# A change to a kernel

A Trainium2 kernel in raw Bass. Each change is traced through the code before it is run; then its result is given, and at the end why.

## The kernel

This version passes the check below. Parts that the changes do not touch are left out, as marked.

~~~python
from contextlib import ExitStack
import numpy as np
import concourse.bass as bass
from concourse import mybir
F32 = mybir.dt.float32
F32R = mybir.dt.float32r
BF16 = mybir.dt.bfloat16
I32 = mybir.dt.int32
U16 = mybir.dt.uint16
U32 = mybir.dt.uint32
ALU = mybir.AluOpType
ACT = mybir.ActivationFunctionType
AX = mybir.AxisListType
P = 128
BATCH, SEQ, DIM = 2, 512, 512
TILES = BATCH * SEQ // P
QT = SEQ // P
KT = DIM // P
# ... lines 19 to 26 left out
class Names:
# ... lines 28 to 30 left out
    def sb(self, name, shape, dt=F32):
        return self.ctx.enter_context(self.nc.sbuf_tensor(f"{self.prefix}_{name}", shape, dt))
    def early(self, name, shape, dt=F32):
        with self.nc.sbuf_tensor(f"{self.prefix}_{name}", shape, dt) as buffer:
            return buffer
    def ps(self, name, shape, dt=F32):
        return self.ctx.enter_context(self.nc.psum_tensor(f"{self.prefix}_{name}", shape, dt))
    def sem(self, name):
        self.sems.append(self.nc.alloc_semaphore(f"{self.prefix}_{name}"))
        return self.sems[-1]
# ... lines 41 to 43 left out
def load_block(nc, m, d):
    with ExitStack() as ctx:
        n = Names(nc, ctx, "load")
        loaded = n.sem("loaded")
        block = ctx.enter_context(nc.Block())
        @block.sync
        def _(sp):
# ... lines 51 to 53 left out
            sp.dma_start(m.mask[:, :, :].bitcast(U16), d["mask"]).then_inc(loaded, 16)
            sp.wait_ge(loaded, 64)
def layernorm_block(nc, m, prefix):
    with ExitStack() as ctx:
# ... lines 58 to 65 left out
        s_stats, s_aggr, s_var, s_std, s_rstd = [n.sem(k) for k in ("stats", "aggr", "var", "std", "rstd")]
        s_xn, s_turned, s_hi, s_lo = [n.sem(k) for k in ("xn", "turned", "hi", "lo")]
# ... lines 68 to 110 left out
def store_block(nc, m, d):
    with ExitStack() as ctx:
        n = Names(nc, ctx, "store")
        stored = n.sem("stored")
# ... lines 115 to 119 left out
def ffn0_block(nc, m, d, prefix):
# ... lines 121 to 124 left out
    with ExitStack() as ctx:
# ... lines 126 to 145 left out
        s_load, s_gate, s_ga, s_delta, s_merged, s_hi, s_lo = [
            n.sem(k) for k in ("load", "gate", "ga", "delta", "merged", "hi", "lo")]
        s_bias, s_y, s_x = [n.sem(k) for k in ("bias", "y", "x")]
# ... lines 149 to 163 left out
        def _(dve):
# ... lines 165 to 177 left out
            then(dve.tensor_scalar(used[:, :], count[:, :], 2.0, None, ALU.is_ge))
# ... lines 179 to 224 left out
def ffn1_block(nc, m, d, prefix):
# ... lines 226 to 229 left out
    with ExitStack() as ctx:
# ... lines 231 to 255 left out
        s_load, s_whi, s_wlo, s_proj, s_h, s_r, s_ratio, s_hw, s_turned, s_thi, s_tlo, s_bias, s_y, s_x = [
            n.sem(k) for k in ("load", "whi", "wlo", "proj", "h", "route", "ratio", "hw", "turned", "thi", "tlo",
# ... lines 258 to 390 left out
class Units:
    def __init__(self, n, per_turn, fills, together, vdim, causal=True, sum_in_v=False,
                 probs=None, o_sb=None, probsT_odd=None, score_banks=2):
        self.per_turn, self.fills, self.together, self.vdim = per_turn, fills, together, vdim
        self.causal, self.sum_in_v = causal, sum_in_v
        self.per_batch = QT * together
        self.batches = per_turn // self.per_batch
        self.scores = [n.ps(f"scores{i}", [P, SEQ]) for i in range(score_banks)]
# ... lines 399 to 406 left out
        self.probs = n.sb("probs", [P, 4, SEQ]) if probs is None else probs
        if together == 1:
            self.probsT = n.sb("probsT", [P, 4, QT, P])
        else:
            shape = [P, QT, together, QT, P]
            self.probsT = [n.sb("probsT", shape), n.sb("probsT_odd", shape) if probsT_odd is None else probsT_odd]
        self.s_scores, self.s_max, self.s_exp, self.s_recip, self.s_turned = [
            n.sem(k) for k in ("scores", "max", "exp", "recip", "turned")]
        self.s_scaled = [n.sem("scaled_even"), n.sem("scaled_odd")]
        self.s_copied = [n.sem("copied_even"), n.sem("copied_odd")]
        self.s_pv, self.s_fill, self.s_hi, self.s_lo = [n.sem(k) for k in ("pv", "fill", "outhi", "outlo")]
# ... lines 418 to 420 left out
    def dve_start(self, dve):
        for s in (self.s_max, self.s_recip, self.s_scaled[0], self.s_copied[0], self.s_lo):
            dve.sem_inc(s, HEAD)
    def act_start(self, act):
        for s in (self.s_exp, self.s_copied[1], self.s_hi):
# ... lines 426 to 428 left out
    def keys(self, qt):
        return qt + 1 if self.causal else QT
    def wait_scores_bank(self, pe, i, u):
        pe.wait_ge(self.s_exp, done(i * self.per_turn + u - len(self.scores)))
    def score(self, pe, m, i, u, qt, q, k_of, mask, mask_by):
# ... lines 434 to 437 left out
        pe.matmul(s[:, qt * P:width], mask_by, mask, start=False, stop=False)
# ... lines 439 to 441 left out
    def turn(self, pe, m, i, u, qt):
        if self.sum_in_v:
            pe.wait_ge(self.s_exp, done(i * self.per_turn + u))
# ... lines 445 to 447 left out
        for k in range(self.keys(qt)):
            last = pe.transpose(self.turned[u % 2][:, k, :], self.probs[:, u % 4, k * P:(k + 1) * P], m.ident[:, :])
        last.then_inc(self.s_turned, 1)
    def times_v(self, pe, i, u, qt, fill, v_of):
# ... lines 452 to 454 left out
        for k in range(self.keys(qt)):
            last = pe.matmul(self.out[fill % len(self.out)][:, qt, :], v_of(k), self.probsT[:, u % 4, k, :], start=k == 0,
# ... lines 457 to 461 left out
    def times_v_together(self, pe, i, h, fill, v_of):
        self.wait_probs(pe, i, h)
        pe.wait_ge(self.s_lo, done(i * self.fills + fill - len(self.out)))
        for k in range(QT):
            first = k if self.causal else 0
            for e in range(self.together):
                last = pe.matmul(self.out[fill % len(self.out)][e * self.vdim:(e + 1) * self.vdim, first:QT, :].rearrange(
                    "v t q -> v (t q)"), v_of(e, k), self.probsT[h % 2][:, k, e, first:QT, :].rearrange(
# ... lines 470 to 476 left out
    def maximum(self, dve, i, u, qt):
        dve.wait_ge(self.s_scores, done(i * self.per_turn + u))
        dve.wait_ge(self.s_exp, done(i * self.per_turn + u - 4))
        dve.tensor_reduce(self.negmax[:, u % 4:u % 4 + 1], self.scores[u % len(self.scores)][:, 0:self.keys(qt) * P],
                          AX.X, ALU.max, negate=True).then_inc(self.s_max, 1)
    def invert(self, dve, i, u):
        dve.wait_ge(self.s_exp, done(i * self.per_turn + u))
        dve.reciprocal(self.recip[:, u % 4:u % 4 + 1], self.sum[:, u % 4:u % 4 + 1]).then_inc(self.s_recip, 1)
    def scale(self, eng, i, u, qt):
        eng.wait_ge(self.s_recip, done(i * self.per_turn + u))
        p = self.probs[:, u % 4, 0:self.keys(qt) * P]
# ... lines 488 to 496 left out
    def slot(self, u, qt):
        if self.together == 1:
            return self.probsT[:, u % 4, 0:self.keys(qt), :]
        return self.probsT[u // self.per_batch % 2][:, 0:self.keys(qt), u % self.together, qt, :]
# ... lines 501 to 518 left out
    def exponential(self, act, i, u, qt):
        act.wait_ge(self.s_max, done(i * self.per_turn + u))
# ... lines 521 to 523 left out
        act.activation(self.probs[:, u % 4, 0:width], self.scores[u % len(self.scores)][:, 0:width], ACT.Exp,
                       bias=self.negmax[:, u % 4:u % 4 + 1], **into).then_inc(self.s_exp, 1)
# ... lines 526 to 528 left out
class TwoPassUnits(Units):
    def __init__(self, n, fills, together, vdim, probsT_odd):
        self.fills, self.together, self.vdim, self.causal = fills, together, vdim, False
        self.by_query = [n.ps(f"by_query{i}", [P, SEQ]) for i in range(2)]
        self.by_key = [n.ps(f"by_key{i}", [P, SEQ]) for i in range(2)]
# ... lines 534 to 538 left out
        self.shifted = n.sb("shifted", [P, BATCH, QT, P], F32R)
        self.probsT = [n.sb("probsT", [P, QT, together, QT, P]), probsT_odd]
        self.s_scores, self.s_max, self.s_maxT, self.s_shifted, self.s_by_key, self.s_exp = [
            n.sem(k) for k in ("scores", "max", "maxT", "shifted", "by_key", "exp")]
        self.s_fill, self.s_lo, self.s_recip = [n.sem(k) for k in ("fill", "outlo", "recip")]
    def pe_start(self, pe):
        for s in (self.s_scores, self.s_maxT, self.s_by_key, self.s_fill):
            pe.sem_inc(s, HEAD)
    def dve_start(self, dve):
        for s in (self.s_max, self.s_shifted, self.s_lo, self.s_recip):
            dve.sem_inc(s, HEAD)
    def act_start(self, act):
        act.sem_inc(self.s_exp, HEAD)
    def of(self, i, b, u):
        return i * (BATCH * QT * self.together) + (b * (QT * self.together) + u)
    def score(self, pe, i, b, u, queries, keys):
        pe.wait_ge(self.s_max, done(self.of(i, b, u - 2)))
        pe.matmul(self.by_query[u % 2][:, :], queries, keys, start=True, stop=True).then_inc(self.s_scores, 1)
    def transpose_maxima(self, pe, m, i, b):
        pe.wait_ge(self.s_max, done(self.of(i, b, QT * self.together - 1)))
# ... lines 559 to 562 left out
    def score_by_key(self, pe, i, b, u, keys, rows):
        if u == 0:
            pe.wait_ge(self.s_shifted, done(i * BATCH + b))
        pe.wait_ge(self.s_exp, done(self.of(i, b, u - 2)))
        pe.matmul(self.by_key[u % 2][:, :], keys, self.shifted[rows, b, :, :].rearrange("p t q -> p (t q)"),
                  start=True, stop=True).then_inc(self.s_by_key, 1)
    def wait_probs(self, pe, i, b):
        pe.wait_ge(self.s_exp, done(self.of(i, b, QT * self.together - 1)))
    def maximum(self, dve, i, b, u, column):
        dve.wait_ge(self.s_scores, done(self.of(i, b, u)))
        dve.tensor_reduce(self.negmax[:, b, u // self.together, column:column + 1], self.by_query[u % 2][:, :],
                          AX.X, ALU.max, negate=True).then_inc(self.s_max, 1)
    def shift(self, dve, i, b, queries):
        dve.wait_ge(self.s_maxT, done(i * BATCH + b))
        dve.tensor_tensor(self.shifted[:, b, :, :].rearrange("p t q -> p (t q)"),
                          self.maxT[:, :, :].rearrange("p t q -> p (t q)"), queries.bitcast(F32),
                          ALU.add).then_inc(self.s_shifted, 1)
    def exponential(self, act, i, b, u, fill):
        act.wait_ge(self.s_by_key, done(self.of(i, b, u)))
        act.wait_ge(self.s_fill, done(i * self.fills + fill - self.fills))
        act.activation(self.probsT[b][:, u // self.together, u % self.together, :, :].rearrange("p t q -> p (t q)"),
                       self.by_key[u % 2][:, :], ACT.Exp).then_inc(self.s_exp, 1)
def project_block(nc, m, d, prefix, w_name, bias_name):
    with ExitStack() as ctx:
# ... lines 587 to 592 left out
        s_load, s_whi, s_wlo, s_turned, s_hi, s_lo, s_bias, s_y, s_x = [
            n.sem(k) for k in ("load", "whi", "wlo", "turned", "hi", "lo", "bias", "y", "x")]
# ... lines 595 to 647 left out
def attn0a_block(nc, m, d, prefix):
    QLAT, KVLAT, HD = 12, 4, 16
    ROWS = 3 * KVLAT
    MAX_ROW = ROWS
    TURNS, PER = HEADS // 4, 4 * QT
    N = BATCH * SEQ
    G = 4
    FILL = {s: n for n, s in enumerate([("O", 0), ("T", 0), ("O", 1), ("T", 1)])}
    with ExitStack() as ctx:
# ... lines 657 to 677 left out
        proj = [n.ps(f"proj{i}", [P, SEQ]) for i in range(2)]
        s_load, s_ones, s_hi, s_lo, s_lat, s_latev, s_kmix, s_vps, s_v = [
            n.sem(k) for k in ("load", "ones", "hi", "lo", "lat", "latev", "kmix", "vps", "vready")]
        s_now, s_vnow, s_qps, s_qhi, s_qlo, s_q = [n.sem(k) for k in ("now", "vnow", "qps", "qhi", "qlo", "q")]
# ... lines 682 to 708 left out
        def _(act):
# ... lines 710 to 713 left out
            for g in range(4):
                act.wait_ge(s_lat, g + 1)
                act.activation(lat[:, g // 2, bass.ts(g % 2, SEQ)], proj[g % 2][:, :], ACT.Identity,
# ... lines 717 to 724 left out
            def split_queries(i):
                for b in range(BATCH):
                    act.wait_ge(s_qps, 2 * i + (b + 1 + HEAD))
                    act.wait_ge(s_q, 2 * i + (b - 1 + HEAD))
                    act.activation(part_hi[:, bass.ts(b, SEQ)], proj[b][:, :], ACT.Copy, scale=0.5).then_inc(s_qhi, 1)
                    act.activation(part_sel[:, bass.ts(b, SEQ)], proj[b][:, :], ACT.Copy,
# ... lines 731 to 742 left out
        def _(dve):
# ... lines 744 to 765 left out
            def split_queries(i):
                for b in range(BATCH):
                    dve.wait_ge(s_qhi, 4 * i + (2 * b + 2 + HEAD))
                    dve.wait_ge(s_q, 2 * i + (b - 1 + HEAD))
                    dve.scalar_tensor_tensor(part_lo[:, bass.ts(b, SEQ)], proj[b][:, :], 0.5,
                                             part_hi[:, bass.ts(b, SEQ)].bitcast(F32),
                                             ALU.mult, ALU.subtract).then_inc(s_qlo, 1)
            def mix_queries(i, b):
                dve.wait_ge(c.s_shifted, done(i * BATCH + b - 2))
                dve.wait_ge(s_qlo, 2 * i + (b + 1 + HEAD))
                dve.scalar_tensor_tensor(queries[:, bass.ts(b, SEQ)], part_lo[:, bass.ts(b, SEQ)],
                                         row_kind[:, 3:4], part_sel[:, bass.ts(b, SEQ)].bitcast(F32),
# ... lines 778 to 782 left out
            def turn(i, first, last):
                for b in range(BATCH):
                    before = (i - 1, 1) if b == 0 else (i, 0)
                    after = (i, 1) if b == 0 else (i + 1, 0)
                    c.shift(dve, i, b, queries[:, bass.ts(b, SEQ)])
# ... lines 788 to 813 left out
        def _(pe):
            pe.wait_ge(s_lo, 1)
            for g in range(4):
                if g >= 2:
                    pe.wait_ge(s_latev, g - 1)
                for k in range(KT):
                    last = mm3(pe, proj[g % 2][:, :], pair(down_hi, down_lo, slice(None), k, bass.ts(g // 2, P)),
                               pair(m.xnT_hi, m.xnT_lo, slice(None), k, bass.ts(g % 2, SEQ)),
# ... lines 822 to 834 left out
            def project_queries(i):
                pe.wait_ge(s_now, 2 * i + (2 + HEAD))
                for b in range(BATCH):
                    pe.wait_ge(s_q, 2 * i + (b - 1 + HEAD))
                    mm3(pe, proj[b][:, :], (wqk_now_hi[:, :], wqk_now_lo[:, :]),
                        pair(lat_hi, lat_lo, slice(0, QLAT + 1), bass.ts(b, SEQ)), start=True, stop=True)\
                        .then_inc(s_qps, 1)
            def scores(i, b, u):
                qt, j = divmod(u, G)
                rows = slice(32 * j, 32 * j + ROWS)
                if u == 0:
                    pe.wait_ge(s_q, 2 * i + (b + 1 + HEAD))
                c.score(pe, i, b, u, queries[rows, bass.ts(b * QT + qt, P)], keys[rows, bass.ts(b, SEQ)])
            def scores_by_key(i, b, u):
                kt, j = divmod(u, G)
                rows = slice(32 * j, 32 * j + MAX_ROW + 1)
                c.score_by_key(pe, i, b, u, keys[rows, bass.ts(b * QT + kt, P)], rows)
# ... lines 852 to 881 left out
def attn0b_block(nc, m, d, prefix):
    G = HEADS // 8
# ... lines 884 to 886 left out
    TURNS, PER = 8, BATCH * G * QT
    STEPS = [("W", k) for k in range(KT)] + [("B", t) for t in range(6)] + [("K", 0), ("B", 6), ("B", 7)]
    STEPS += [("C", 0), ("C", 1), ("K", 1)]
    for t in range(2, TILES):
        STEPS += [("C", t), ("Q", t - 2)]
    STEPS += [("Q", TILES - 2), ("Q", TILES - 1)]
    PROJ = {s: n for n, s in enumerate([s for s in STEPS if s[0] in "WBC"] + [("E", t) for t in range(TILES)])}
# ... lines 894 to 896 left out
    FILL = {s: n for n, s in enumerate([s for s in STEPS if s[0] in "KQ"] + [("O", h) for h in range(BATCH * G)])}
    units = [(b, j, qt) for b in range(BATCH) for j in range(G) for qt in range(QT)]
    LAG = 4
    with ExitStack() as ctx:
# ... lines 901 to 920 left out
        s_down, s_tables, s_small, s_big, s_dhi, s_dlo = [
            n.sem(k) for k in ("down", "tables", "small_in", "big_in", "down_hi", "down_lo")]
        s_shi, s_slo, s_bhi, s_blo = [n.sem(k) for k in ("small_hi", "small_lo", "big_hi", "big_lo")]
        s_proj, s_projfree, s_projhi, s_rope, s_added = [
            n.sem(k) for k in ("proj", "projfree", "projhi", "rope", "added")]
        block = ctx.enter_context(nc.Block())
        NP = len(PROJ)
        def bank(kind, t):
# ... lines 929 to 958 left out
        def _(pool):
# ... lines 960 to 963 left out
            def prepare(i):
                for kind, t in STEPS:
# ... lines 966 to 1001 left out
        def output(eng, i, h, high):
            b, j = divmod(h, G)
            f = FILL["O", h]
            view = lambda x: x[:, j, bass.ts(b, SEQ)].rearrange("p (t q) -> p t q", q=P)
# ... lines 1006 to 1010 left out
        def _(act):
# ... lines 1012 to 1014 left out
            def prepare(i):
                for kind, t in STEPS:
# ... lines 1017 to 1022 left out
                    elif kind == "K":
                        c.hi(act, i, FILL[kind, t], kT_hi[:, bass.ts(t, SEQ)].rearrange("p (t q) -> p t q", q=P),
# ... lines 1025 to 1053 left out
        def _(dve):
# ... lines 1055 to 1077 left out
            def prepare(i):
                for kind, t in STEPS:
# ... lines 1080 to 1089 left out
                    elif kind == "K":
                        view = lambda x: x[:, bass.ts(t, SEQ)].rearrange("p (t q) -> p t q", q=P)
# ... lines 1092 to 1095 left out
            def add_output(i, t):
                f = PROJ["E", t]
                dve.wait_ge(s_proj, i * NP + (f + 1))
                dve.tensor_tensor(m.x[:, t, :], m.x[:, t, :], proj[bank("E", t)][:, :], ALU.add).then_inc(s_projfree, 1)
# ... lines 1100 to 1120 left out
        def _(pe):
            pe.wait_ge(s_dlo, 1)
            c.pe_start(pe)
            def project(i, kind, t, width, lhs, rhs, n_k):
                f = PROJ[kind, t]
                projection_taken(i, f - 1 if kind == "E" and t < QT - 1 else f - 2)
                for k in range(n_k):
                    last = mm3(pe, proj[bank(kind, t)][:, 0:width], lhs(k), rhs(k), start=k == 0, stop=k == n_k - 1)
# ... lines 1129 to 1136 left out
            def prepare(i):
                for kind, t in STEPS:
# ... lines 1139 to 1174 left out
            def turn(i):
                prepare(i)
                for s in range(PER + 5):
                    if s < PER:
# ... lines 1179 to 1181 left out
                        c.score(pe, m, i, s, qt,
                                pair(qT_hi, qT_lo, slice(None), j, bass.ts(b * QT + qt, P)),
                                lambda w: pair(kT_hi, kT_lo, slice(None), bass.ds(b * SEQ, w)),
                                m.mask[:, 0, :], m.ident16[:, :])
# ... lines 1186 to 1197 left out
def attn1a_block(nc, m, d, prefix):
    G, TURNS = 4, HEADS // 4
# ... lines 1200 to 1204 left out
    STEPS = [("W", 0), ("W", 1), ("C", 0), ("C", 1)]
    for t in range(2, TILES):
        STEPS += [("C", t), ("Q", t - 2)] + ([("G", t - 3)] if t in (3, 4) else [])
    STEPS += [("Q", TILES - 2), ("Q", TILES - 1)]
    PROJ = {s: n for n, s in enumerate([s for s in STEPS if s[0] != "Q"] + [("E", t) for t in range(TILES)])}
# ... lines 1210 to 1217 left out
    with ExitStack() as ctx:
# ... lines 1219 to 1240 left out
        s_wa, s_tables, s_wahi, s_walo, s_a, s_acopy, s_sq, s_ms, s_rms, s_rrms, s_ln, s_krot, s_kadd, s_lat, s_lhi, \
            s_llo = [n.sem(k) for k in ("wa", "tables", "wahi", "walo", "a", "acopy", "sq", "ms", "rms", "rrms",
                                        "ln", "krot", "kadd", "lat", "lhi", "llo")]
        s_in, s_rhi, s_rlo, s_proj, s_projhi, s_free, s_rope, s_added = [
            n.sem(k) for k in ("in", "rhi", "rlo", "proj", "projhi", "free", "rope", "added")]
# ... lines 1246 to 1249 left out
        def bank(kind, t):
# ... lines 1251 to 1288 left out
        def out_view(x, h):
            b, pr = divmod(h, 2)
            return x[:, 2 * pr, bass.ts(b, SEQ)].rearrange("p (t q) -> p t q", q=P)
        @block.scalar
        def _(act):
# ... lines 1294 to 1311 left out
            def split_rotary(i):
                act.wait_ge(s_in, i * (16 * IN) + 16 * IN)
                for k, rows in ((0, P), (1, Q2)):
                    act.activation(wq_hi[0:rows, k, :, LAT:HD], wr_in[0:rows, k, :, :], ACT.Copy,
                                   scale=q_norm[0:rows, k:k + 1]).then_inc(s_rhi, 1)
            with act.Fori(0, TURNS) as i:
                split_rotary(i)
                for kind, t in STEPS:
# ... lines 1320 to 1322 left out
                    if kind == "W":
                        rows = (P, Q2)[t]
                        act.activation(wq_hi[0:rows, t, :, 0:LAT], proj[f % 2][0:rows, 0:G * LAT].rearrange(
                            "p (g x) -> p g x", g=G), ACT.Copy, scale=q_norm[0:rows, t:t + 1]).then_inc(s_projhi, 1)
# ... lines 1327 to 1344 left out
        def _(dve):
# ... lines 1346 to 1392 left out
            def add_output(i, t):
                f = PROJ["E", t]
                dve.wait_ge(s_proj, i * NP + (f + 1))
                dve.tensor_tensor(m.x[:, t, :], m.x[:, t, :], proj[bank("E", t)][:, :], ALU.add).then_inc(s_free, 1)
            with dve.Fori(0, TURNS) as i:
                dve.wait_ge(s_rhi, 2 * i + 2)
                for k, rows in ((0, P), (1, Q2)):
                    dve.scalar_tensor_tensor(wq_lo[0:rows, k, :, LAT:HD], wr_in[0:rows, k, :, :],
                                             q_norm[0:rows, k:k + 1], wq_hi[0:rows, k, :, LAT:HD].bitcast(F32),
                                             ALU.mult, ALU.subtract).then_inc(s_rlo, 1)
                for kind, t in STEPS:
# ... lines 1404 to 1408 left out
                    else:
                        f = PROJ[kind, t]
                        dve.wait_ge(s_projhi, i * len(ACTS) + (ACTS[kind, t] + 1))
                        if kind == "W":
                            rows = (P, Q2)[t]
                            dve.scalar_tensor_tensor(
                                wq_lo[0:rows, t, :, 0:LAT],
                                proj[f % 2][0:rows, 0:G * LAT].rearrange("p (g x) -> p g x", g=G),
                                q_norm[0:rows, t:t + 1], wq_hi[0:rows, t, :, 0:LAT].bitcast(F32),
# ... lines 1418 to 1440 left out
        def _(pe):
# ... lines 1442 to 1466 left out
            def project(i, kind, t, rows):
                f = PROJ[kind, t]
                bank_taken(i, f - 1 if kind == "E" and t < QT - 1 else f - 2)
                for k, (lhs, rhs) in enumerate(rows):
                    last = mm3(pe, proj[bank(kind, t)][:, :], lhs, rhs, start=k == 0, stop=k == len(rows) - 1)
# ... lines 1472 to 1477 left out
            with pe.Fori(0, TURNS) as i:
                pe.wait_ge(s_in, i * (16 * IN) + 16 * IN)
                for kind, t in STEPS:
                    if kind == "W":
                        f = PROJ[kind, t]
                        bank_taken(i, f - 2)
                        rows = (P, Q2)[t]
                        for j in range(G):
                            last = pe.matmul(proj[f % 2][0:rows, j * LAT:(j + 1) * LAT],
                                             wn_in[:, j, t * P:t * P + rows], wk_in[:, j, :], start=True, stop=True)
# ... lines 1488 to 1495 left out
                    elif kind == "C":
# ... lines 1497 to 1499 left out
                        project(i, kind, t, [
                            (pair(latT_hi, latT_lo, slice(0, rows), k, bass.ts(t, P)),
                             (wq_hi[0:rows, k, :, :].rearrange("p g x -> p (g x)"),
                              wq_lo[0:rows, k, :, :].rearrange("p g x -> p (g x)")))
                            for k, rows in ((0, P), (1, Q2))])
                    else:
                        f = FILL[kind, t]
                        pe.wait_ge(c.s_lo, done(i * c.fills + f - 2))
                        pe.wait_ge(s_projhi, i * len(ACTS) + (ACTS["C", t] + 1))
                        pe.wait_ge(s_added, done(i * TILES + t))
                        for r in range(G):
                            last = pe.transpose(c.out[f % 2][:, r, :], q_tok[:, t % 2, r, :], m.ident[:, :])
                        last.then_inc(c.s_fill, 1)
                for s in range(PER + 6):
                    if s < PER:
                        b, j, qt = units[s]
                        if s == 0:
                            pe.wait_ge(c.s_lo, done(i * c.fills + FILL["Q", TILES - 1]))
                        c.score(pe, m, i, s, qt, pair(qT_hi, qT_lo, slice(None), j, bass.ts(b * QT + qt, P)),
                                lambda w: pair(latT_hi, latT_lo, slice(None), 2, bass.ds(b * SEQ, w)),
                                m.mask[:, 0, :], m.ident16[:, :])
                    if 3 <= s < PER + 3:
                        c.turn(pe, m, i, s - 3, units[s - 3][2])
                    if s >= 13 and (s - 13) % 8 == 0:
                        h = (s - 13) // 8
                        c.times_v_together(pe, i, h, FILL["O", h],
                                           lambda e, k: lat_tok[:, h // 2 * QT + k, QLORA:QLORA + LAT])
                    if s >= 26 and (s - 26) % 3 == 0 and (s - 26) // 3 < QT - 1:
                        project_output(i, (s - 26) // 3)
                for t in range(QT - 1, TILES):
                    project_output(i, t)
def attn1b_block(nc, m, d, prefix):
    G, TURNS, HD = 4, HEADS // 4, 16
    PAIRS, ROWS = 2, 64
    USED = 3 * HD
    STEPS = TURNS * BATCH
    THIRDS = 3
    GROUPS = [(3, 0), (2, 0), (3, 1), (2, 1), (1, None), (0, None)]
    BY_KEY = [(0, (0,)), (0, (1,)), (0, (2,)), (0, (3,)), (1, (0,)), (1, (1,)), (1, (2,)), (1, (3,)),
              (2, (0, 2)), (2, (1, 3)), (3, (0, 2)), (3, (1, 3))]
    NG, NU = len(GROUPS), len(BY_KEY)
    EXP_OF_KT = [4, 8, 10, 12]
    fills = [(kind, 0, p) for p in range(PAIRS) for kind in "KQ"]
    for step in range(STEPS + 1):
        if step >= 1:
            fills += [("M", step - 1, p) for p in range(PAIRS)]
        if step + 1 < STEPS:
            fills += [(kind, step + 1, p) for p in range(PAIRS) for kind in "KQ"]
    FILL = {f: at + 1 for at, f in enumerate(fills)}
    with ExitStack() as ctx:
        n = Names(nc, ctx, prefix)
        with ExitStack() as first:
            take_sb = lambda name, shape, dt=F32: first.enter_context(nc.sbuf_tensor(f"{prefix}_{name}", shape, dt))
            w_in = take_sb("w_in", [P, KT, DIM])
            w_hi, w_lo = take_sb("w_hi", [P, KT, DIM], F32R), take_sb("w_lo", [P, KT, DIM], F32R)
            raw = take_sb("raw", [P, 2, DIM])
            part_a, part_b = take_sb("part_a", [P, 2, DIM]), take_sb("part_b", [P, 2, DIM])
            bias = take_sb("bias", [P, THIRDS * DIM])
        probsT_even = n.sb("probsT", [P, QT, G, QT, P])
        shifted = n.sb("shifted", [P, 2, PAIRS, SEQ], F32R)
        o_sb = n.sb("o_sb", [P, 2, QT, P])
        probsT = [probsT_even, m.probsT_odd]
        cos_sin = n.sb("cos_sin", [P, 2, QT, 3, HD // 2])
        ident408 = n.sb("ident408", [P, P], BF16)
        k_tok, v_tok = n.sb("k_tok", [P, TILES, DIM]), n.sb("v_tok", [P, TILES, DIM])
        k_parts = n.sb("k_parts", [P, 2, QT, G, ROWS])
        q_parts = n.sb("q_parts", [P, 2, QT, G, ROWS])
        v_now = n.sb("v_now", [P, 2, QT, G, 2 * HD])
        k_mix = n.sb("k_mix", [P, 3, PAIRS, SEQ], F32R)
        q_mix = n.sb("q_mix", [P, 2, PAIRS, SEQ], F32R)
        negmax = n.sb("negmax", [P, 2, PAIRS, QT, 2, ROWS])
        recip = n.sb("recip", [P, 2, QT, G])
        by_query = [n.ps(f"by_query{i}", [P, 2, SEQ]) for i in range(2)]
        by_key = [n.ps(f"by_key{i}", [P, SEQ]) for i in range(2)]
        aux, out = n.ps("aux", [P, QT, P]), n.ps("out", [P, QT, P])
        proj = [by_query[0][:, 0, :], by_query[1][:, 0, :]]
        s_load, s_w, s_whi, s_wlo, s_proj, s_raw, s_rope, s_tok, s_zero = [
# ... lines 1577 to 1583 stand in the diff
            return bass.ts(step // BATCH, G * HD)
        def tiles(step):
            b = step % BATCH
            return slice(b * QT, (b + 1) * QT)
        def heads(x):
            return x.rearrange("p t (g x) -> p t g x", g=G)
        @block.sync
        def _(sp):
            for dst, name in ((cos_sin[:, :, :, :, :], "c1_cos_sin"), (ident408[:, :].bitcast(U16), "ident408")):
                sp.dma_start(dst, d[name]).then_inc(s_load, 16)
            sp.dma_start(bias[:, :], d["c1_bias"].partition_broadcast(P)).then_inc(s_load, 16)
            for third in range(THIRDS):
                if third:
                    sp.wait_ge(s_wlo, third)
                sp.dma_start(w_in[:, :, :], d["c1_w"][third].rearrange("(k p) o -> p k o", p=P)).then_inc(s_w, 16)
        @block.gpsimd
        def _(pool):
            pool.memset(v_now[:, :, :, :, HD:2 * HD], 0.0).then_inc(s_zero, 1)
            pool.memset(k_parts[:, :, :, :, USED:ROWS], 0.0).then_inc(s_zero, 1)
            pool.memset(q_parts[:, :, :, :, USED:ROWS], 0.0).then_inc(s_zero, 1)
            pool.memset(negmax[:, :, :, :, :, :], 0.0).then_inc(s_zero, 1)
            pool.wait_ge(s_zero, 4)
            pool.memset(v_now[:, :, :, :, HD:HD + 1], 1.0).then_inc(s_zero, 1)
            pool.memset(k_parts[:, :, :, :, USED:USED + 1], 1.0).then_inc(s_zero, 1)
            for n_rot in range(2 * TILES):
                third, t = divmod(n_rot, TILES)
                into = (m.tok, k_tok)[third]
                pool.wait_ge(s_rope, 3 * n_rot + 3)
# ... lines 1612 to 1618 stand in the diff
                pool.tensor_tensor(k[:, :, :, 2 * HD:USED], heads(k_tok[:, tiles(step), columns(step)]),
                                   k[:, :, :, 0:HD], ALU.subtract).then_inc(s_kparts, 1)
                pool.wait_ge(s_qhi, step + 1)
                pool.tensor_tensor(q[:, :, :, HD:2 * HD], heads(m.tok[:, tiles(step), columns(step)]),
                                   q[:, :, :, 0:HD], ALU.subtract).then_inc(s_qparts, 1)
                pool.tensor_copy(q[:, :, :, 2 * HD:USED], q[:, :, :, 0:HD]).then_inc(s_qparts, 1)
                if step == 0:
                    pool.wait_ge(s_raw, THIRDS * TILES)
                if step >= 2:
# ... lines 1628 to 1633 stand in the diff
                act.wait_ge(s_w, 16 * (third + 1))
                if third:
                    act.wait_ge(s_proj, TILES * third)
                act.activation(w_hi[:, :, :], w_in[:, :, :], ACT.Copy).then_inc(s_whi, 1)
            def split_keys(step):
                if step >= 2:
                    act.wait_ge(s_aux, FILL["K", step - 2, 1])
                act.activation(k_parts[:, step % 2, :, :, 0:HD].bitcast(F32R),
                               heads(k_tok[:, tiles(step), columns(step)]), ACT.Copy).then_inc(s_khi, 1)
            def split_queries(step):
                if step >= 2:
                    act.wait_ge(s_aux, FILL["Q", step - 2, 1])
                act.activation(q_parts[:, step % 2, :, :, 0:HD].bitcast(F32R),
                               heads(m.tok[:, tiles(step), columns(step)]), ACT.Copy).then_inc(s_qhi, 1)
            def take_keys(step, p):
                act.wait_ge(s_aux, FILL["K", step, p])
                if step >= 3:
                    act.wait_ge(s_by_key, NU * (step - 2))
                act.activation(k_mix[:, step % 3, p, :], aux[:, :, :].rearrange("p t q -> p (t q)"),
                               ACT.Copy).then_inc(s_kmix, 1)
            def exponential(step, u):
                kt, js = BY_KEY[u]
                width = (QT - kt) * P
                act.wait_ge(s_by_key, NU * step + u + 1)
                if u == 0 and step >= 2:
                    act.wait_ge(s_pv, QT * (step - 1))
                into = probsT[step % 2][:, kt, js[0]:js[-1] + 1:2, kt:QT, :].rearrange("p g t q -> p g (t q)")
                act.activation(into, by_key[u % 2][:, 0:len(js) * width].rearrange("p (g x) -> p g x", x=width),
                               ACT.Exp).then_inc(s_exp, 1)
            def output(step):
                act.wait_ge(s_pv, QT * (step + 1))
                if step >= 2:
                    act.wait_ge(s_turned, step - 1)
                act.activation(o_sb[:, step % 2, :, :], out[:, :, :], ACT.Copy).then_inc(s_osb, 1)
            act.wait_ge(s_tok, 2 * TILES)
            for step in range(2):
                split_keys(step)
                split_queries(step)
            for p in range(PAIRS):
                take_keys(0, p)
            for step in range(STEPS + 2):
                for g in range(NG):
                    if g == 0 and 2 <= step:
                        exponential(step - 2, NU - 2)
                        exponential(step - 2, NU - 1)
                    if g >= 1 and 1 <= step <= STEPS:
                        exponential(step - 1, 2 * g - 2)
                        exponential(step - 1, 2 * g - 1)
                    if g in (2, 4) and step + 1 < STEPS:
                        take_keys(step + 1, g // 2 - 1)
                    if g == 2 and 2 <= step:
                        output(step - 2)
                    if g == 3 and step + 2 < STEPS:
                        split_keys(step + 2)
                    if g == 5 and step + 2 < STEPS:
                        split_queries(step + 2)
        @block.vector
        def _(dve):
            dve.wait_ge(s_load, 48)
            def split_weights(third):
                dve.wait_ge(s_whi, third + 1)
                dve.tensor_tensor(w_lo[:, :, :], w_in[:, :, :], w_hi[:, :, :].bitcast(F32),
                                  ALU.subtract).then_inc(s_wlo, 1)
            def take(step):
                third, t = divmod(step, TILES)
                dve.wait_ge(s_proj, step + 1)
                into = v_tok[:, t, :] if third == 2 else raw[:, step % 2, :]
                dve.tensor_tensor(into, proj[step % 2], bias[:, bass.ts(third, DIM)], ALU.add).then_inc(s_raw, 1)
                if third == 2:
                    return
                if step >= 2:
# ... lines 1705 to 1724 left out
            def maximum(step, g):
                qt, p = GROUPS[g]
                width = (qt + 1) * P
                scores = by_query[g % 2]
                dve.wait_ge(s_by_query, NG * step + g + 1)
                if g == 0 and step >= 2:
                    dve.wait_ge(s_aux, FILL["M", step - 2, 1])
                if p is None:
                    dve.tensor_reduce(negmax[:, step % 2, :, qt, :, USED].rearrange("p a e -> p e a"),
                                      scores[:, :, 0:2 * width].rearrange("p e (a x) -> p e a x", a=PAIRS),
                                      AX.X, ALU.max, negate=True).then_inc(s_max, 1)
                else:
                    dve.tensor_reduce(negmax[:, step % 2, p, qt, :, USED], scores[:, :, 0:width],
                                      AX.X, ALU.max, negate=True).then_inc(s_max, 1)
            def shift(step, p):
                dve.wait_ge(s_aux, FILL["M", step, p])
                if step >= 2:
                    dve.wait_ge(s_by_key, NU * (step - 1))
                dve.tensor_tensor(shifted[:, step % 2, p, :], aux[:, :, :].rearrange("p t q -> p (t q)"),
# ... lines 1744 to 1755 left out
            for step in range(STEPS + 2):
                for g in range(NG):
                    if step < STEPS:
                        maximum(step, g)
                    if g < 2 and 1 <= step <= STEPS:
                        shift(step - 1, g)
                    if g in (3, 5) and step + 1 < STEPS:
                        take_queries(step + 1, (g - 3) // 2)
                    if g == 4 and step >= 2:
                        to_tokens(step - 2)
        @block.tensor
        def _(pe):
            for step in range(THIRDS * TILES):
                third, t = divmod(step, TILES)
                if t == 0:
                    pe.wait_ge(s_wlo, third + 1)
                if step >= 2:
                    pe.wait_ge(s_raw, step - 1)
                for k in range(KT):
                    last = mm3(pe, proj[step % 2], pair(m.xnT_hi, m.xnT_lo, slice(None), k, bass.ts(t, P)),
                               pair(w_hi, w_lo, slice(None), k), start=k == 0, stop=k == KT - 1)
                last.then_inc(s_proj, 1)
            pe.wait_ge(s_raw, THIRDS * TILES)
            pe.wait_ge(s_zero, 6)
            mask = m.mask[:, 1, :]
            def aux_free(fill):
                at = FILL[fill] - 2
                if at < 0:
                    return
                kind, step, p = fills[at]
                taken = {"K": s_kmix, "Q": s_qmix, "M": s_shifted}[kind]
                pe.wait_ge(taken, PAIRS * step + p + 1)
            def turn_parts(kind, step, p):
                parts = k_parts if kind == "K" else q_parts
                pe.wait_ge(s_kparts if kind == "K" else s_qparts, 2 * step + 2)
                aux_free((kind, step, p))
                for r in range(QT):
                    last = pe.transpose(aux[:, r, :], parts[:, step % 2, r, 2 * p:2 * p + 2, :].rearrange(
                        "p g x -> p (g x)"), m.ident[:, :])
                last.then_inc(s_aux, 1)
            def turn_maxima(step, p):
                pe.wait_ge(s_max, NG * (step + 1))
                aux_free(("M", step, p))
                for qt in range(QT):
                    last = pe.transpose(aux[:, qt, :], negmax[:, step % 2, p, qt, :, :].rearrange("p e x -> p (e x)"),
                                        m.ident[:, :])
                last.then_inc(s_aux, 1)
            def scores(step, g):
                qt, p = GROUPS[g]
                width = (qt + 1) * P
                if NG * step + g >= 2:
                    pe.wait_ge(s_max, NG * step + g - 1)
                if g in (0, 2):
                    pe.wait_ge(s_kmix, PAIRS * step + g // 2 + 1)
                    pe.wait_ge(s_qmix, PAIRS * step + g // 2 + 1)
                for a in range(PAIRS) if p is None else (p,):
                    at = a * width if p is None else 0
                    for e in range(2):
                        rows = slice(ROWS * e, ROWS * (e + 1))
                        pe.matmul(by_query[g % 2][:, e, at:at + width], q_mix[rows, step % 2, a, bass.ts(qt, P)],
                                  k_mix[rows, step % 3, a, 0:width], start=True, stop=False)
                    for e in range(2):
                        last = pe.matmul(by_query[g % 2][:, e, at + qt * P:at + width], ident408[:, :], mask,
                                         start=False, stop=True)
                last.then_inc(s_by_query, 1)
            def scores_by_key(step, u):
                kt, js = BY_KEY[u]
                width = (QT - kt) * P
                if NU * step + u >= 2:
                    pe.wait_ge(s_exp, NU * step + u - 1)
                if u in (0, 2):
                    pe.wait_ge(s_shifted, PAIRS * step + u // 2 + 1)
                for i, j in enumerate(js):
# ... lines 1829 to 1840 stand in the diff
                        pe.wait_ge(s_out, step)
                for j in range(G):
                    last = pe.matmul(out[2 * HD * j:2 * HD * (j + 1), kt:QT, :].rearrange("v t q -> v (t q)"),
                                     v_now[:, step % 2, kt, j, :],
                                     probsT[step % 2][:, kt, j, kt:QT, :].rearrange("p t q -> p (t q)"),
                                     start=kt == 0, stop=kt == QT - 1)
                last.then_inc(s_pv, 1)
            def back_to_tokens(step):
                pe.wait_ge(s_osb, step + 1)
                for qt in range(QT):
                    last = pe.transpose(out[:, qt, :], o_sb[:, step % 2, qt, :], m.ident[:, :])
                last.then_inc(s_turned, 1)
            for p in range(PAIRS):
                for kind in "KQ":
                    turn_parts(kind, 0, p)
            for step in range(STEPS + 2):
                for g in range(NG):
                    if step < STEPS:
                        scores(step, g)
                    if g == 0 and step >= 2:
                        scores_by_key(step - 2, NU - 2)
                        scores_by_key(step - 2, NU - 1)
                        times_v(step - 2, 1)
                        times_v(step - 2, 2)
                    if g < 2 and 1 <= step <= STEPS:
                        turn_maxima(step - 1, g)
                    if g >= 1 and 1 <= step <= STEPS:
                        scores_by_key(step - 1, 2 * g - 2)
                        scores_by_key(step - 1, 2 * g - 1)
                    if g >= 2 and step + 1 < STEPS:
                        turn_parts("KQ"[g % 2], step + 1, g // 2 - 1)
                    if g == 1 and step >= 2:
                        times_v(step - 2, 3)
                    if g == 3 and step >= 2:
                        back_to_tokens(step - 2)
                    if g == 5 and 1 <= step <= STEPS:
                        times_v(step - 1, 0)
def lay_out_attention(o, a):
    t = np.transpose
    kv, q = a["L0_attn_a_Wkv_d"], a["L0_attn_a_Wq_d"]
    rows = np.zeros((DIM, 4, 32), np.float32)
    rows[:, :, 0:12] = np.tile(kv, 3)[:, None, :]
    both = np.zeros((DIM, P), np.float32)
    both[:, 0:12], both[:, 32:36] = q, kv
    o["a0_down"] = np.concatenate([rows.reshape(DIM, P), both], 1)
    bias = np.zeros((P, 2), np.float32)
    bias.reshape(4, 32, 2)[:, 0:12, 0] = np.tile(a["L0_attn_a_bkv_d"], 3)
    bias.reshape(4, 32, 2)[:, 12, 0] = 1.0
    bias[0:12, 1], bias[12, 1], bias[32:36, 1] = a["L0_attn_a_bq_d"], 1.0, a["L0_attn_a_bkv_d"]
    o["a0_down_bias"] = bias
    wqk = np.concatenate([a["L0_attn_a_W_qk"], a["L0_attn_a_b_qk"][None]], 0).reshape(13, 8, 4, 1, 4)
    spread = np.zeros((13, 8, 4, 8, 4), np.float32)
    spread[:, :, :, 0:3, :] = wqk
    o["a0_wqk"] = spread.reshape(13, 8 * P)
    o["a0_wv"], o["a0_bv"] = a["L0_attn_a_Wv_u"], a["L0_attn_a_bv_u"]
    o["a0_wo"], o["a0_bo"] = a["L0_attn_a_Wo"], a["L0_attn_a_bo"]
    order = np.concatenate([np.arange(0, 32), np.arange(64, 96), np.arange(32, 64), np.arange(96, 128)])
    o["b0_down"] = a["L0_attn_b_Wdk"]
    upk = t(a["L0_attn_b_Wupk"].reshape(8, 64, DIM), (0, 2, 1))
    upv = t(a["L0_attn_b_Wupv"].reshape(8, 128, DIM), (0, 2, 1))
    o["b0_up"] = np.concatenate([upk, upv], 2)
    o["b0_rot"] = t(a["L0_attn_b_Wkr"].reshape(8, 64, DIM), (0, 2, 1))
    wq = a["L0_attn_b_Wq"].reshape(8, 4, 128, DIM)[:, :, order]
    o["b0_q"] = t(wq.reshape(8, DIM, DIM), (0, 2, 1))
    o["b0_o"] = t(a["L0_attn_b_Wo"]).reshape(8, DIM, DIM)
    turned = np.concatenate([np.arange(0, 64, 2), np.arange(1, 64, 2)])
    kva = a["L1_attn_a_wkv_a"]
    o["b1_down"] = t(np.concatenate([a["L1_attn_a_wq_a"], kva[0:64], kva[64:128][turned]], 0))
    norm = np.zeros((2, P), np.float32)
    norm.reshape(-1)[0:192] = a["L1_attn_a_q_norm_w"]
    o["b1_q_norm"], o["b1_kv_norm"] = t(norm), a["L1_attn_a_kv_norm_w"]
# ... lines 1912 to 1920 left out
def attn1b(nc, m, d, prefix):
    with nc.sbuf_tensor(f"{prefix}_tok", [P, TILES, DIM], F32) as m.tok:
        attn1b_block(nc, m, d, prefix)
        project_block(nc, m, d, prefix + "o", "c1_wo", "c1_bo")
def attn0a(nc, m, d, prefix):
    with nc.sbuf_tensor(f"{prefix}_tok", [P, TILES, DIM], F32) as m.tok:
# ... lines 1927 to 1933 left out
def build(nc, d):
    with ExitStack() as ctx:
        m = Model()
        m.x = ctx.enter_context(nc.sbuf_tensor("x_resident", [P, TILES, DIM], F32))
        with nc.sbuf_tensor("xnT", [P, 2, KT, TILES * P], F32R) as xnT:
            m.xnT_hi, m.xnT_lo = xnT[:, 0], xnT[:, 1]
        m.probsT_odd = ctx.enter_context(nc.sbuf_tensor("probsT_odd", [P, QT, 4, QT, P], F32))
        m.ident = ctx.enter_context(nc.sbuf_tensor("ident_f32", [P, P], F32))
        m.ident16 = ctx.enter_context(nc.sbuf_tensor("ident_bf16", [P, P], BF16))
        m.mask = ctx.enter_context(nc.sbuf_tensor("mask_bf16", [P, 2, P], BF16))
# ... lines 1944 to 1948 left out
def shape_constants():
# ... lines 1950 to 1954 left out
    c["mask"] = bf16(np.stack([later * np.float32(-1e30), later * np.float32(-163.0)], 1))
# ... lines 1956 to 1960 left out
    ang = np.outer(np.arange(SEQ, dtype=np.float32), inv)
# ... lines 1962 to 1968 left out
    ang = np.outer(np.arange(SEQ, dtype=np.float32), freq)
# ... lines 1970 to 1974 left out
    ang = np.arange(SEQ, dtype=np.float32)[:, None] * (1.0 / 10000.0 ** (np.arange(0, 8, dtype=np.float32) / 8))
# ... lines 1976 to 1980 left out
    c["ident408"] = bf16(np.eye(P) * 408)
# ... lines 1982 to 1999 left out
def kernel(**inputs):
# ... lines 2001 to 2008 left out
    d["out"] = nc.dram_tensor("out_y", (BATCH, SEQ, DIM), F32, kind="ExternalOutput").ap()
    build(nc, d)
    return run_bass_kernel_spmd(nc, [arrays], core_ids=[0]).results[0]["out_y"]
~~~

## The check

Each version is built for the chip and then run in the instruction-level simulator with its race detector on. The run must end, and the outputs must be finite and agree with the reference within bounds. A version can fail by a data race, a semaphore race, a deadlock, NaN or inf, wrong values, a read of memory that it has not written, or a refusal by the build. The simulator fills memory that was never written with NaN and refuses most reads of bytes that still belong to an earlier tile. The race detector takes semaphore waits and drains, with what follows from them, as order. Queue order serves between TensorE's matmuls and transposes, except in the row-tile case below; on another engine it does not order a compute instruction's write after an earlier compute instruction's read, whatever the distance. It also counts as data races, when nothing orders them, two engines on one PSUM bank and 32-partition quadrant, reads included; two matmuls from different row tiles of one tiling mode into one bank and quadrant; and two Pool instructions in which different Q7 cores both read or both write the same 16 partitions, the cores being counted from each operand's start partition. A wait on an engine's compute instruction covers its earlier compute instructions. Most reads of SBUF or PSUM bytes last written under another tensor's name are refused, padding included.

## Change 1, to the kernel above

~~~diff
--- before.py
+++ after.py
@@ -1577,7 +1577,7 @@
             n.sem(k) for k in ("load", "w", "whi", "wlo", "proj", "raw", "rope", "tok", "zero")]
         s_khi, s_qhi, s_kparts, s_qparts, s_vnow = [n.sem(k) for k in ("khi", "qhi", "kparts", "qparts", "vnow")]
         s_aux, s_kmix, s_qmix, s_shifted = [n.sem(k) for k in ("aux", "kmix", "qmix", "shifted")]
-        s_by_query, s_max, s_by_key, s_exp = [n.sem(k) for k in ("by_query", "max", "by_key", "exp")]
+        s_by_query, s_max, s_by_key, s_exp, s_causal = [n.sem(k) for k in ("by_query", "max", "by_key", "exp", "causal")]
         s_pv, s_osb, s_turned, s_recip, s_out = [n.sem(k) for k in ("pv", "osb", "turned", "recip", "tokens")]
         block = ctx.enter_context(nc.Block())
         def columns(step):
@@ -1612,7 +1612,13 @@
                 pool.tensor_tensor(into[:, t, :], part_a[:, n_rot % 2, :], part_b[:, n_rot % 2, :],
                                    ALU.add).then_inc(s_tok, 1)
             pool.wait_ge(s_tok, 2 * TILES)
-            for step in range(STEPS):
+            zero = pool.to_reg(0.0)
+            def keep_causal(step, kt):
+                pool.wait_ge(s_exp, NU * step + EXP_OF_KT[kt])
+                probs = probsT[step % 2][:, kt, :, kt, :]
+                pool.affine_select(probs, probs, [[0, G], [1, P]], ALU.is_ge, zero, base=0,
+                                   channel_multiplier=-1).then_inc(s_causal, 1)
+            def parts(step):
                 k, q = k_parts[:, step % 2], q_parts[:, step % 2]
                 pool.wait_ge(s_khi, step + 1)
                 pool.tensor_copy(k[:, :, :, HD:2 * HD], k[:, :, :, 0:HD]).then_inc(s_kparts, 1)
@@ -1628,6 +1634,13 @@
                     pool.wait_ge(s_pv, QT * (step - 1))
                 pool.tensor_copy(v_now[:, step % 2, :, :, 0:HD], heads(v_tok[:, tiles(step), columns(step)]))\
                     .then_inc(s_vnow, 1)
+            parts(0)
+            parts(1)
+            for step in range(STEPS):
+                for kt in range(QT):
+                    keep_causal(step, kt)
+                    if kt == 0 and step + 2 < STEPS:
+                        parts(step + 2)
         @block.scalar
         def _(act):
             for third in range(THIRDS):
@@ -1829,12 +1842,12 @@
                     a, e = divmod(j, 2)
                     rows = slice(ROWS * e, ROWS * (e + 1))
                     bank = by_key[u % 2][:, i * width:(i + 1) * width]
-                    pe.matmul(bank, k_mix[rows, step % 3, a, bass.ts(kt, P)], shifted[rows, step % 2, a, kt * P:SEQ],
-                              start=True, stop=False)
-                    last = pe.matmul(bank[:, 0:P], mask, ident408[:, :], start=False, stop=True)
+                    last = pe.matmul(bank, k_mix[rows, step % 3, a, bass.ts(kt, P)],
+                                     shifted[rows, step % 2, a, kt * P:SEQ], start=True, stop=True)
                 last.then_inc(s_by_key, 1)
             def times_v(step, kt):
                 pe.wait_ge(s_exp, NU * step + EXP_OF_KT[kt])
+                pe.wait_ge(s_causal, QT * step + kt + 1)
                 if kt == 0:
                     pe.wait_ge(s_vnow, step + 1)
                     if step >= 1:
~~~

### Trace

1. Hunks in order.
 - Hunk 1 adds a semaphore `s_causal` beside `s_by_query, s_max, s_by_key, s_exp`.
 - Hunk 2, on Pool, replaces `for step in range(STEPS):` by a register `zero`, a helper `keep_causal(step, kt)` working in place on `probsT[step % 2][:, kt, :, kt, :]`, and a function `parts(step)` holding the old loop body (`k_parts`, `q_parts`, `v_now`).
 - Hunk 3 calls `parts(0)`, `parts(1)`, then per step runs four `keep_causal` calls, with `parts(step + 2)` after the one for `kt == 0`.
 - Hunk 4, on TensorE, drops the mask matmul into `by_key` and makes the remaining matmul `start=True, stop=True`. `times_v` gains a wait on `s_causal` at `QT * step + kt + 1`.

2. Shape and sense of the select. `probsT[step % 2]` is [P, QT, G, QT, P], so the slice is [128, 4, 128]: key on the partition, head, query within the tile. The pattern `[[0, G], [1, P]]` with `channel_multiplier=-1` gives query minus key, and `ALU.is_ge` keeps query at or after key. That is the causal triangle of the diagonal tile. Tiles with query tile above kt need no mask, and those below kt are never written or read, since `times_v` reads `kt:QT`. The values agree with the removed additive mask. The operand is in SBUF, as Pool requires, since the Trainium skill bars Pool from PSUM.

3. Can the exponential now overflow where the mask used to push it to zero? The row maximum still comes from causal scores in `by_query`, so masked entries are not bounded by it. Head width is 16, so a large excess over the maximum is not expected, though the size cannot be read from the code. A select would discard it anyway, if it stays finite. This stays a small risk.

4. PSUM groups in `by_key`. For u = 8, `js` is (0, 2), so i = 0 and 1 write columns 0:256 and 256:512 of bank 0, both with e = 0, rows 0:64. The second `start=True` clears the written bits of the bank, but nothing accumulates afterwards, so both halves stand. For u = 9, e = 1 and the bank is 1. A change of row tile in one bank would need u and u+2 to differ in e: u = 0 and 2 both have e = 0, 1 and 3 both e = 1, 6 and 8 both e = 0. In addition `pe.wait_ge(s_exp, NU * step + u - 1)` puts the read of u-2 before the write of u. No conflict here.

5. Ordering of the select against ScalarE and TensorE. The select for kt waits `s_exp` at `NU * step + EXP_OF_KT[kt]`, with 4, 8, 10, 12 matching the last u for each kt in `BY_KEY`. TensorE waits `s_causal` at 1, 2, 3, 4 for step 0, incremented only by Pool in that order. The rewrite of `probsT[0]` by ScalarE at step 2 waits `s_pv` at 4, behind the matmuls that waited for the selects. Data order closes.

6. Pool order, first trips. `parts(0)` and `parts(1)` take no wait from `if step >= 2:`. Their inputs come from the two `split_keys`/`split_queries` calls that ScalarE makes before its main loop. Then `keep_causal(0, 0)` waits `s_exp` at 4. ScalarE issues `exponential(0, 0..3)` at its loop step 1, g = 1 and 2. TensorE issues the matching `scores_by_key(0, 0..3)` at its loop step 1, g = 1 and 2, before `turn_parts("K", 2, 0)` in that same g = 2. So `s_causal` reaches 1.

7. Can TensorE stall at `turn_parts("K", 2, 0)`? It waits `s_kparts` at 2 * 2 + 2 = 6. Pool next runs `parts(2)`: `s_khi` at 3 comes from `split_keys(2)` at ScalarE loop step 0, g = 3, and the K copy and subtract then raise `s_kparts` to 6. `s_qhi` at 3 comes from loop step 0, g = 5, so `s_qparts` reaches 6 too. TensorE continues, and this suspicion closes.

8. The tail of `parts(2)`. The body still has `if step >= 2:` leading to `pool.wait_ge(s_pv, QT * (step - 1))` before `pool.tensor_copy(v_now[:, step % 2, ...`. For step = 2 the wait is `s_pv` >= 4. `s_pv` rises by one per `times_v` call, so 4 means `times_v(0, 0)` through `times_v(0, 3)` have all completed, since `v_now[:, 0]` is about to be overwritten. Who can supply them?

9. TensorE: `times_v(0, 0)` runs at loop step 1, g = 5, waits `s_causal` >= 1, which is met, and `s_pv` becomes 1. `times_v(0, 1)` comes at loop step 2, g = 0, and waits `s_causal` >= QT * 0 + 1 + 1 = 2. The second increment comes only from `keep_causal(0, 1)`.

10. In Pool's stream `keep_causal(0, 1)` stands after `parts(2)`, because `if kt == 0 and step + 2 < STEPS: parts(step + 2)` runs inside trip kt = 0. `STEPS` is `TURNS * BATCH` with `BATCH = 2` and `TURNS = HEADS // 4`; the value of `HEADS` is left out, but 4 * 16 * `TURNS` columns span `DIM` = 512 (`heads` and `columns` step by 64), so `TURNS` is 8 and `STEPS` is 16. So `parts(2)` is reached. Pool waits for `s_pv` 4 while `s_pv` is 1; TensorE waits for `s_causal` 2 while it is 1.

11. Could another engine break the ring? `s_pv` is incremented by `last.then_inc(s_pv, 1)` in `times_v` only, and `s_causal` in `keep_causal` only. TensorE runs its stream in order and cannot reach `times_v(0, 2)` or `times_v(0, 3)` first; Pool cannot skip its own wait. In the old kernel the same `s_pv` wait was harmless, since `times_v` needed nothing later from Pool.

12. Middle and last trips. For any step s up to STEPS - 3, `parts(s + 2)` would wait `s_pv` >= 4(s + 1), needing selects kt = 1..3 of step s, which stand behind it. The last two steps have no `parts` call and would run, but step 0 never gets past.

13. Weighing. Up to the stall the printed orders hold: the select follows `s_exp`, TensorE follows `s_causal`, and step 0 and 1 buffers are first uses. The legality of `affine_select` with `zero` from `to_reg` is something the Trainium skill does not say; a refusal there is a lesser possibility, as is an inf from step 3. The ring of steps 8 to 10 is met on every schedule: Pool at `s_pv` >= 4 and TensorE at `s_causal` >= 2. The forecast is a run that hangs.

Verdict before the run: it deadlocks (chance of passing: 2 in 100).

### Result

The version deadlocked.

~~~text
DeadlockException: Deadlock detected!
simulate(): machine quiescent with 48 timeline(s) still parked — deadlock:
  core 0 I-10210: parked on SemWait { wait: SyncWait { sync_type: semaphore, id: 114, ant_name: Some("attn1b_6_aux"), wait_mode: sem_ge_imm, wait_value: Some(15), wait_reg: None }, receive_overhead_ns: 7 }
  core 0 I-11118: parked on SemWait { wait: SyncWait { sync_type: semaphore, id: 122, ant_name: Some("attn1b_6_causal"), wait_mode: sem_ge_imm, wait_value: Some(2), wait_reg: None }, receive_overhead_ns: 29 }
[cut]
~~~

## Trying a fix

Steps 8 to 10 found it. The printed `causal` wait for 2 is TensorE in `times_v(0, 1)`; the `aux` wait for 15 is VectorE in `shift(1, 0)`, downstream, since `FILL["M", 1, 0]` is 15 and `turn_maxima(1, 0)` follows. Pool's `pv` line is likely among those cut.

~~~diff
--- before.py
+++ after.py
@@ -1629,4 +1629,5 @@
                                    q[:, :, :, 0:HD], ALU.subtract).then_inc(s_qparts, 1)
                 pool.tensor_copy(q[:, :, :, 2 * HD:USED], q[:, :, :, 0:HD]).then_inc(s_qparts, 1)
+            def values(step):
                 if step == 0:
                     pool.wait_ge(s_raw, THIRDS * TILES)
@@ -1635,6 +1636,7 @@
                 pool.tensor_copy(v_now[:, step % 2, :, :, 0:HD], heads(v_tok[:, tiles(step), columns(step)]))\
                     .then_inc(s_vnow, 1)
-            parts(0)
-            parts(1)
+            for step in range(2):
+                parts(step)
+                values(step)
             for step in range(STEPS):
                 for kt in range(QT):
@@ -1642,4 +1644,6 @@
                     if kt == 0 and step + 2 < STEPS:
                         parts(step + 2)
+                if step + 2 < STEPS:
+                    values(step + 2)
         @block.scalar
         def _(act):
~~~

The `v_now` copy for step + 2 now follows all four selects of step, so its `s_pv` wait can be met. Key and query parts stay after kt 0, because TensorE needs them before it issues the scores behind the second select. `times_v(step, 3)` comes at g = 1, before `turn_parts` for step + 3 at g = 2, so the later Pool wait closes no ring. Counts are unchanged. An overflow of unmasked exponentials, or a select fault in later trips, remains a small risk. Chance of passing: 88 in 100.

The patched version passed the check.

The run confirms that the ring was the only fault the check could see, and that the unmasked exponentials and later selects hold on these inputs; no chip ran it. The patch cures the fault and keeps the whole change. As in change 1, the `s_pv` wait for step + 2 stands before `keep_causal(step + 1, 0)`, so that select also waits for `times_v(step, 3)`, which its data does not require.

## Why change 1 failed

The rule comes from the code: Pool and TensorE each run their stream in order, and they may not both be held at waits where each needs an increment that stands behind the other's wait. Before the change the `s_pv` wait was harmless, because TensorE needed no select from Pool to finish `times_v`. A chip would hang too (not run): the Trainium skill lists unsatisfiable semaphore waits as a usual cause of hangs.

The trace in hindsight. Steps 8 to 10 decided it, and they hold.

Step 6 is false in "Their inputs come from the two `split_keys`/`split_queries` calls": those write only columns `0:HD` of `k_parts` and `q_parts`; `k_tok` and `m.tok` are Pool's own writes, and `v_tok` is VectorE's, guarded by `s_raw`.

Step 10 inferred `TURNS` 8 and `STEPS` 16 because the value of `HEADS` is left out; the ring needs only more than two steps. Step 3 rested on a guess about score size; the patched version keeps the unmasked exponential, and its outputs were finite in the check. It also keeps the `affine_select`, so the doubt of step 13 about its legality is settled for the build.

To carry over. When a new per-tile step on one engine is placed in a loop whose body already waits for the consumer's finished count, check that every increment of that engine that the consumer needs to reach that count stands before the wait in the engine's stream.
